# A change to a kernel

A Trainium2 kernel in raw Bass. Each change is traced through the code before it is run; then its result is given, and at the end why.

## The inputs

From the reference program:

~~~python
kernel_name = 'mk_gnn_resnorm_d4_gnn_r32_61b624'
~~~

The reference program's inputs, by name, type and shape:

~~~text
x: float32 [3125, 64]
src: int32 [100000]
dst: int32 [100000]
edge_attr_64: float32 [100000, 64]
edge_type_8: int32 [100000]
L0_gnn_W_self: float32 [64, 64]
L0_gnn_b_self: float32 [64]
L0_gnn_W: float32 [8, 64, 64]
L0_gnn_att_src: float32 [8, 64]
L0_gnn_att_dst: float32 [8, 64]
L0_gnn_bias: float32 [8, 64]
L1_gnn_weight1: float32 [64, 64]
L1_gnn_weight2: float32 [64, 64]
L2_gnn_W_msg: float32 [3, 64, 64]
L2_gnn_W_self: float32 [3, 64, 64]
L2_gnn_b: float32 [3, 64]
L3_gnn_u: float32 [16, 32]
L3_gnn_W1: float32 [128, 128]
L3_gnn_b1: float32 [128]
L3_gnn_W2: float32 [128, 128]
L3_gnn_b2: float32 [128]
L3_gnn_Wa: float32 [128, 224]
L3_gnn_ba: float32 [128]
L3_gnn_Wb: float32 [64, 128]
L3_gnn_bb: float32 [64]
~~~

## The kernel

This version passes the check below. Parts that the changes do not touch are left out, as marked.

~~~python
from contextlib import ExitStack
import concourse.bass as bass
from concourse import mybir
from concourse.alu_op_type import AluOpType as ALU
ACT = mybir.ActivationFunctionType
AX = mybir.AxisListType.X
F32 = mybir.dt.float32
BF16 = mybir.dt.bfloat16
F16 = mybir.dt.float16
I32 = mybir.dt.int32
U32 = mybir.dt.uint32
P = 128
# ... lines 13 to 21 left out
EC = -(-E // P)
EP = EC * P
GN = P // R
NG = PAD_NODE // GN + 1
GW = 208
B = 8
NB0 = -(-((E + (NG - 1) * (P - 1)) // P + -(-(EP - E) // P)) // (2 * B)) * 2
NB3 = -(-(EC + NT + 1) // (2 * B)) * 2
NV = P * B
CR = (EP + P) // (20 * P) * P
MW = 7
RW = MW + D
# ... lines 34 to 39 left out
CW = 512
DC = -(-NP // CW)
RING = 6
AW = NT * GN
SW = AW + NT
# ... lines 45 to 47 left out
HELD = 4
# ... lines 49 to 54 left out
        self.eng, self.sem, self.n = eng, sem, 0
# ... lines 56 to 114 left out
def edge_keys(nc, k):
    with Stage(nc) as c:
        def sb(name, shape, dt=F32):
            return c.enter_context(nc.sbuf_tensor(name, shape, dt))
        def sem(name):
            return c.semaphore(name)
# ... lines 121 to 130 left out
        low = sb("low", [P, 98 * 8])
        high_hot = sb("high_hot", [P, 98 * 8, 16], BF16)
        low_hot = sb("low_hot", [P, 98 * 8, 16], BF16)
        rec = sb("rec", [P, EC, MW])
# ... lines 135 to 141 left out
        loaded, key_step, hot_ready, hist_ready = sem("loaded"), sem("key_step"), sem("hot_ready"), sem("hist_ready")
# ... lines 143 to 149 left out
        def _(sp):
# ... lines 151 to 155 left out
            sp.dma_start(k.meta[0:EP, :].rearrange("(p j) c -> p j c", p=P), rec[:]).then_inc(rec_written, 16)
# ... lines 157 to 176 left out
        def _(dve):
# ... lines 178 to 183 left out
            v.memset(high[:, EC:], -1.0).then_inc(key_step, 1)
            step.n += 1
            step(v.tensor_copy(high[:, 0:EC], tmp_i[:]))
            v.memset(low[:, EC:], -1.0).then_inc(key_step, 1)
            step.n += 1
            step(v.scalar_tensor_tensor(low[:, 0:EC], high[:, 0:EC], -16.0, low[:, 0:EC], ALU.mult, ALU.add))
            v.tensor_tensor(high_hot[:], high[:].unsqueeze(2).to_broadcast([P, 784, 16]),
                            k.iota_row[:, 0:16].unsqueeze(1).to_broadcast([P, 784, 16]),
                            ALU.is_equal).then_inc(hot_ready, 1)
            v.tensor_tensor(low_hot[:], low[:].unsqueeze(2).to_broadcast([P, 784, 16]),
                            k.iota_row[:, 0:16].unsqueeze(1).to_broadcast([P, 784, 16]),
                            ALU.is_equal).then_inc(hot_ready, 1)
            v.tensor_copy(src_f[:], src_i[:]).then_inc(key_step, 1)
            v.tensor_copy(dst_f[:], dst_i[:]).then_inc(key_step, 1)
            v.tensor_copy(next_f[:], next_i[:]).then_inc(key_step, 1)
            step.n += 3
            step(v.tensor_copy(type_f[:], type_i[:]))
            v.scalar_tensor_tensor(rec[:, :, 0].bitcast(U32), src_f[:], float(R), type_f[:], ALU.mult,
                                   ALU.add).then_inc(key_step, 1)
            v.scalar_tensor_tensor(rec[:, :, 1], dst_f[:], float(R), type_f[:], ALU.mult,
                                   ALU.add).then_inc(key_step, 1)
            v.tensor_copy(rec[:, :, 2], src_f[:]).then_inc(key_step, 1)
            v.tensor_copy(rec[:, :, 3], dst_f[:]).then_inc(key_step, 1)
            v.tensor_single_scalar(tmp_i[:], src_i[:], 7, ALU.arith_shift_right).then_inc(key_step, 1)
# ... lines 208 to 211 left out
            v.scalar_tensor_tensor(rec[:, :, 4], k.group_f[:], 2.0 * P, rec[:, :, 4], ALU.mult, ALU.add).then_inc(key_step, 1)
# ... lines 213 to 247 left out
def schedule(nc, k):
    with Stage(nc) as c:
        def sb(name, shape, dt=F32):
            return c.enter_context(nc.sbuf_tensor(name, shape, dt))
        def sem(name):
            return c.semaphore(name)
        cnt = sb("cnt", [P, GW])
        cnt3 = sb("cnt3", [P, GW // 8])
        up_i = sb("up_i", [P, GW], I32)
# ... lines 257 to 264 left out
        table_i = sb("table_i", [P, 4, B], I32)
        start_i = sb("start_own", [P, 4], I32)
# ... lines 267 to 270 left out
        loaded, step_sem, ready, written = sem("sched_loaded"), sem("sched_step"), sem("table_ready"), sem("table_written")
        block = c.enter_context(nc.Block())
        @block.sync
        def _(sp):
            sp.dma_start(cnt[:], k.count_row.partition_broadcast(P)).then_inc(loaded, 16)
            sp.wait_ge(ready, 1)
            for i in range(4):
                sp.dma_start(k.visit_i[i, :].rearrange("(p j) -> p j", p=P), table_i[:, i, :]).then_inc(written, 16)
            for i in range(2):
                sp.dma_start(k.visit_f[i, 1:1 + NV].rearrange("(p j) -> p j", p=P), group[:, i, :]).then_inc(written, 16)
            sp.dma_start(k.start_i, start_i[:]).then_inc(written, 16)
            sp.dma_start(k.visit_f[:, 0:1], k.minus_one[0:2, :]).then_inc(written, 16)
            sp.wait_ge(written, 16 * 8)
        @block.vector
        def _(dve):
# ... lines 286 to 290 left out
            step(v.memset(scrap[:], float(SLOTS - 1)))
# ... lines 292 to 296 left out
            for i, (counts, w) in enumerate(((cnt, GW), (cnt3, GW // 8))):
                step(v.tensor_scalar(visits[:, 0:w], counts[:], float(P - 1), None, ALU.add))
# ... lines 299 to 302 left out
                step(v.scalar_tensor_tensor(short[:, 0:w], visits[:, 0:w], -float(P), counts[:], ALU.mult, ALU.add))
# ... lines 304 to 311 left out
                step(v.scalar_tensor_tensor(off[:, i, :], k.visit_col[:], float(P), off[:, i, :], ALU.mult, ALU.add))
                step(v.tensor_scalar(off[:, i, :], off[:, i, :], float(EP), None, ALU.min))
                step(v.tensor_scalar(group[:, i, :], group[:, i, :], float(NG if i == 0 else NT), None, ALU.min))
                step(v.tensor_copy(table_i[:, 2 * i, :], off[:, i, :]))
                step(v.tensor_copy(table_i[:, 2 * i + 1, :], group[:, i, :]))
                if i == 0:
                    step(v.tensor_scalar(scrap[:], ends[:], 0.0, float(SLOTS), ALU.is_equal, ALU.mult))
# ... lines 319 to 328 left out
                    step(v.scalar_tensor_tensor(part[:], since[:], float(B), part[:], ALU.is_lt, ALU.mult))
                    step(v.tensor_scalar(over[:, 0:1], part[:], -1.0, float(B), ALU.mult, ALU.add))
                    step(v.scalar_tensor_tensor(part[:], since[:], 1.0, part[:], ALU.add, ALU.mult))
                    step(v.tensor_scalar(over[:, 1:2], part[:], -1.0, float(B), ALU.mult, ALU.add))
                    step(v.tensor_scalar(part[:], since[:], float(B), None, ALU.is_ge))
                    step(v.scalar_tensor_tensor(part[:], group[:, 0, 0:1], float(NG), part[:], ALU.is_lt, ALU.mult))
                    step(v.tensor_scalar(since[:], first, -float(SLOTS), None, ALU.add))
                    step(v.tensor_tensor(over[:, 2:3], since[:], part[:], ALU.mult))
                    step(v.tensor_scalar(over[:, 2:3], over[:, 2:3], float(SLOTS - 1), None, ALU.add))
                    step(v.scalar_tensor_tensor(over[:, 3:4], group[:, 0, 0:1], float(GN), part[:], ALU.mult, ALU.mult))
                    step(v.tensor_copy(start_i[:], over[:]))
            v.tensor_copy(scrap[:, 0:1], zeros[:, 0:1]).then_inc(ready, 1)
def node_tables(nc, k):
    with Stage(nc) as c:
        def sb(name, shape, dt=F32):
            return c.enter_context(nc.sbuf_tensor(name, shape, dt))
        def sem(name):
            return c.semaphore(name)
# ... lines 347 to 350 left out
        rows = sb("rows", [P, 2, R, TW])
        score = sb("score", [P, NT, 2, R])
        tab = sb("tab", [100, 2, 2, P])
# ... lines 354 to 360 stand in the diff
        none = sb("none", [P, SW], F16)
        dst_rest = sb("dst_rest", [P, NV])
        h_ps = c.enter_context(nc.psum_tensor("h_ps", [P, 2, CW], F32))
        s_ps = c.enter_context(nc.psum_tensor("s_ps", [P, 2, CW], F32))
        v_ps = c.enter_context(nc.psum_tensor("v_ps", [P, 4, CW], F32))
        loaded, watt_ps, watt_ready = sem("tables_loaded"), sem("watt_ps"), sem("watt_ready")
# ... lines 367 to 370 left out
        v_loaded, none_ready = sem("v_loaded"), sem("none_ready")
        block = c.enter_context(nc.Block())
        @block.sync
        def _(sp):
            for dst, src in ((w_cat[:], k.w_cat), (w_t[:], k.w_t), (att[:, 0:R], k.att_src), (att[:, R:2 * R], k.att_dst),
                             (k.x_t[:], k.x_cols), (k.x_n[:], k.x_rows.rearrange("(t p) d -> p t d", p=P))):
                sp.dma_start(dst, src).then_inc(loaded, 16)
# ... lines 378 to 386 stand in the diff
                sp.wait_ge(h_copied, t + 1)
                sp.wait_ge(s_copied, t + 1)
                sp.dma_start(k.table[t * P * R:(t + 1) * P * R, :].rearrange("(p r) f -> p (r f)", r=R),
# ... lines 390 to 430 left out
        def _(dve):
# ... lines 432 to 437 left out
            for t in range(NT):
                dve.wait_ge(h_ready, t + 1)
                if t >= 2:
                    dve.wait_ge(row_written[t % 2], 16 * (t // 2))
# ... lines 442 to 448 stand in the diff
            step(v.tensor_copy(k.heavy_i[:], over_any[:]))
            step(v.tensor_scalar(hundred[:, 0:1], k.iota_p[:], 0.0, None, ALU.add))
            step(v.tensor_scalar(hundred[:, 1:2], k.iota_p[:], 100.0, None, ALU.add))
            for a in range(2):
                step(v.tensor_scalar(visit_hot[:, a, :], group_b[0:100, :], hundred[0:100, a:a + 1], None, ALU.is_equal))
# ... lines 454 to 460 stand in the diff
            v.tensor_tensor(k.self_v[:], v_ps[:, 0:2, :].rearrange("p i c -> p (i c)"), k.dst_v[:],
                            ALU.add).then_inc(by_visit_copied, 1)
# ... lines 463 to 467 left out
def group_records(nc, k):
    with Stage(nc) as c:
        def sb(name, shape, dt=F32):
            return c.enter_context(nc.sbuf_tensor(f"gr_{name}", shape, dt))
        def sem(name):
            return c.semaphore(f"gr_{name}")
# ... lines 474 to 481 left out
        place_i = sb("place_i", [P, 1], U32)
        rec = sb("rec", [P, RW])
        before = c.enter_context(nc.psum_tensor("gr_before", [P, CW], F32))
        column = c.enter_context(nc.psum_tensor("gr_column", [P, CW], F32))
        copied, masks_ready, step_sem, hot_ready = sem("copied"), sem("masks_ready"), sem("step"), sem("hot_ready")
        counted, place_ready, loaded, placed = sem("counted"), sem("place_ready"), sem("loaded"), sem("placed")
        passed, skipped, tail_copied = sem("passed"), sem("skipped"), sem("tail_copied")
# ... lines 489 to 494 left out
        def _(sp):
            with sp.If(disorder(mybir.EngineType.SP) > 0):
# ... lines 497 to 502 left out
                sp.dma_start(rec[:, 0:MW], meta[:, 0:MW]).then_inc(loaded, 16)
                sp.dma_start(rec[:, MW:RW], features[:, 0:D]).then_inc(loaded, 16)
                with sp.Fori(1, EC) as j:
                    sp.wait_ge(placed, j * 32)
                    sp.dma_start(rec[:, 0:MW], meta[:, bass.ds(j * MW, MW)]).then_inc(loaded, 16)
                    sp.dma_start(rec[:, MW:RW], features[:, bass.ds(j * D, D)]).then_inc(loaded, 16)
            with sp.Else():
                sp.sem_inc(skipped, 1)
        @block.gpsimd
        def _(pool):
            with pool.If(disorder(mybir.EngineType.Pool) > 0):
# ... lines 514 to 517 left out
                with pool.Fori(0, EC) as j:
                    pool.wait_ge(loaded, j * 32 + 32)
                    pool.wait_ge(place_ready, j + 1)
                    pool.sem_inc(passed, 1)
                    pool.indirect_dma_start(k.attr, bass.IndirectOffsetOnAxis(place_i[:, 0:1], 0), rec[:, MW:RW], None
                                            ).then_inc(placed, 16)
                    pool.indirect_dma_start(k.meta, bass.IndirectOffsetOnAxis(place_i[:, 0:1], 0), rec[:, 0:MW], None
                                            ).then_inc(placed, 16)
                pool.wait_ge(placed, 32 * EC)
            with pool.Else():
                pool.sem_inc(skipped, 1)
        @block.tensor
        def _(pe):
# ... lines 531 to 536 left out
            with pe.Else():
                pe.sem_inc(skipped, 1)
        @block.vector
        def _(dve):
# ... lines 541 to 543 left out
            def body(j, first):
                ch.wait()
                v.tensor_tensor(hot[:], k.group_f[:, bass.ds(j, 1)].to_broadcast([P, GW]), iota_group[:],
                                ALU.is_equal).then_inc(hot_ready, 1)
# ... lines 548 to 562 left out
            with dve.Else():
                dve.sem_inc(skipped, 1)
class Chain:
    def __init__(self, eng, sem):
        self.eng, self.sem, self.base, self.n = eng, sem, 0, 0
# ... lines 568 to 574 left out
    def step(self, ins):
        self(ins)
        self.wait()
class Turn:
    def __init__(self, o, it=None):
        self.o, self.it = o, it
    def __call__(self, per, more=0):
        return self.o * per + more if self.it is None else self.it * (RING * per) + (self.o * per + more)
    def round(self, d):
        r = (self.o + d) // RING
        return r if self.it is None else self.it + r
    def pairs(self, d):
        r = (self.o + d) // 2
        return r if self.it is None else self.it * (RING // 2) + r
    def has(self, d):
        return self.it is not None or 0 <= self.o + d < NB0
    def after(self, d):
        return self.o >= d
def turns(eng, first, step):
    for o in range(first, RING):
        step(Turn(o))
    whole = NB0 // RING - 1
    with eng.Fori(0, whole) as it:
        for o in range(RING):
            step(Turn(RING + o, it))
    for o in range(RING * (whole + 1), NB0 + 2):
        step(Turn(o))
def attention(nc, k):
    with Stage(nc) as c:
        def sb(name, shape, dt=F32):
            return c.enter_context(nc.sbuf_tensor(f"at_{name}", shape, dt))
        def ps(name, shape, dt=F32):
            return c.enter_context(nc.psum_tensor(name, shape, dt))
        def sem(name):
            return c.semaphore(f"at_{name}")
# ... lines 610 to 619 stand in the diff
        hit_t = sb("hit_t", [P, 2, B, P], BF16)
        top = sb("top", [P, 2, B])
        run = sb("run", [P, 2, B + 1])
# ... lines 623 to 637 left out
        near = ps("near_ps", [P, 2, CW])
        rec_loaded = [sem(f"rec_loaded{s}") for s in range(RING)]
        gathered = [sem(f"gathered{s}") for s in range(RING)]
        best_step, fade_step, zed_step, key_step = sem("best_step"), sem("fade_step"), sem("zed_step"), sem("key_step")
# ... lines 642 to 647 left out
                                                             sem("weight_asked"))
        weight_ready, hw_ready, sums_ready, acc_step = (sem("weight_ready"), sem("hw_ready"), sem("sums_ready"),
# ... lines 650 to 656 stand in the diff
        block = c.enter_context(nc.Block())
        PARTS = NB0 // RING - 1
        @block.sync
        def _(sp):
            def load(n, d):
                s = (n.o + d) % RING
                _, offs = nc.values_load_multi_w_load_instructions(
                    k.att_row[0:1, 0, bass.ds(n(B, d * B), B)], engines=[mybir.EngineType.SP],
                    min_val=0, max_val=EP, skip_runtime_bounds_check_because="clamped to the table's end")
                if n.after(RING - d):
                    sp.wait_ge(gathered[s], n.round(d) * (16 * B))
                    sp.sem_inc(passed, 1)
                    sp.wait_ge(hot_ready, n(1, d + 1 - RING))
                for u in range(B):
                    sp.dma_start(rec[:, s, u, :], k.meta[bass.ds(offs[u], P), :]).then_inc(rec_loaded[s], 16)
            def records(it, rows):
# ... lines 673 to 675 left out
                sp.dma_start(k.attr[bass.ds(to + it * CR, rows), :].rearrange("(p r) f -> p (r f)", p=P),
                             k.edge_attr[bass.ds(it * CR, rows), :].rearrange("(p r) f -> p (r f)", p=P)
                             ).then_inc(rec_written, 16)
            def step(n):
                if n.has(4):
                    load(n, 4)
                if n.it is not None and n.o == RING:
                    records(n.it, CR)
            for o in range(4):
                load(Turn(o), 0)
            sp.dma_start(k.acc[:], k.table[0:(NG + 1) * P, :].rearrange("(g k) f -> k g f", k=P)).then_inc(acc_loaded, 16)
# ... lines 687 to 693 left out
            sp.wait_ge(sums_zeroed, 128 * NACC)
            for s in range(2):
# ... lines 696 to 713 stand in the diff
        @block.scalar
        def _(act):
            a = nc.scalar
            def turned(n, d, h):
                s, half = (n.o + d) % 2, slice(4 * h, 4 * h + 4)
                act.wait_ge(masked_ready, n(2, 2 * d + h + 1))
                if h == 0 and n.after(2 - d):
# ... lines 721 to 723 left out
            def hits(n, h):
                s, half = n.o % 2, slice(4 * h, 4 * h + 4)
                if h == 0:
                    act.wait_ge(far_ready, n(1, 1))
                    if n.after(2):
# ... lines 729 to 731 left out
            def keep(n, d, i):
                if i == 0 and n.after(2 - d):
                    act.wait_ge(count_written[(n.o + d) % 2], n.pairs(d) * 16)
                act.wait_ge(near_ready, n(B, d * B + i + 1))
                a.copy(count[:, (n.o + d) % 2, i, 0:AW], near[:, (n.o + d) % 2, 0:AW]).then_inc(count_ready, 1)
            def store(n, d):
                act.wait_ge(count_ready, n(B, d * B + B))
                act.dma_start(k.slots[:, bass.ds(n(B, d * B), B), :], count[:, (n.o + d) % 2, 0:B]
                              ).then_inc(count_written[(n.o + d) % 2], 16)
            def step(n):
                if n.has(1):
                    keep(n, 1, 0)
                    keep(n, 1, 1)
                if n.has(-1):
                    act.wait_ge(weight_asked, n(1))
                    a.activation(weight[:, (n.o + 1) % 2], lz[:, (n.o + 1) % 2], ACT.Exp).then_inc(weight_ready, 1)
                if n.has(1):
                    keep(n, 1, 2)
                if n.has(0):
                    hits(n, 0)
                if n.has(1):
                    keep(n, 1, 3)
                if n.has(0):
                    act.wait_ge(fade_asked, n(1, 1))
                    a.activation(fade[:, n.o % 3], fade_in[:, n.o % 2], ACT.Exp).then_inc(fade_ready, 1)
                if n.has(1):
                    keep(n, 1, 4)
                if n.has(0):
                    hits(n, 1)
                if n.has(1):
                    keep(n, 1, 5)
                    turned(n, 1, 0)
                    keep(n, 1, 6)
                    turned(n, 1, 1)
                    keep(n, 1, 7)
                    store(n, 1)
            turns(act, -1, step)
        @block.tensor
        def _(pe):
            def scores(n, d, h):
                if h == 0:
                    pe.wait_ge(far_ready, n(1, d + 1))
                    if n.after(1 - d):
# ... lines 775 to 778 left out
            def picks(n, h):
                s = n.o % 2
                if h == 0:
                    pe.wait_ge(pick_ready, n(1, 1))
                    pe.wait_ge(hit_t_ready, n(2, 2))
                    if n.after(1):
# ... lines 785 to 789 left out
            def gather_sums(n, d, h):
                s = (n.o + d) % 2
                if h == 0:
                    pe.wait_ge(hw_ready, n(1, d + 1))
                    pe.wait_ge(hit_ready, n(2, 2 * d + 2))
                    if n.after(1 - d):
# ... lines 796 to 801 left out
            def carries(n, d):
                s, past = (n.o + d) % 2, (n.o + d + 1) % 2
                _, at = nc.values_load_multi_w_load_instructions(
                    k.start_row[0:1, bass.ds(n(1, d), 1), 0:2].rearrange("a p c -> a (p c)"),
                    engines=[mybir.EngineType.PE], min_val=0, max_val=B,
                    skip_runtime_bounds_check_because="a visit of a batch, or the zeros behind it")
                if n.after(1 - d):
                    pe.wait_ge(count_ready, n(B, d * B))
                    if n.after(2 - d):
                        pe.wait_ge(deg_added, n(1, d - 1))
                else:
                    pe.wait_ge(run_start, 5)
                for i in range(2):
                    pe.matmul(near[:, s, 0:SW], k.carry_by[:, i, :],
                              count[:, past, bass.ds(at[i], 1), :].rearrange("p i c -> p (i c)"), start=(i == 0), stop=False)
            def counts(n, d, i):
# ... lines 818 to 829 stand in the diff
                if n.has(1):
                    counts(n, 1, 1)
                if n.has(-2):
                    gather_sums(n, -2, 1)
                if n.has(1):
                    counts(n, 1, 2)
                    scores(n, 1, 0)
                    counts(n, 1, 3)
                    scores(n, 1, 1)
                    counts(n, 1, 4)
                if n.has(0):
                    picks(n, 0)
                if n.has(1):
                    counts(n, 1, 5)
                if n.has(0):
                    picks(n, 1)
                if n.has(1):
                    counts(n, 1, 6)
                    counts(n, 1, 7)
            turns(pe, -1, step)
        @block.vector
        def _(dve):
            v = nc.vector
            def pairs(n, d, u):
                return v.tensor_scalar(pair_hot[:, (n.o + d) % 2, u, 0:AW], k.iota_wide[:],
                                       rec[:, (n.o + d) % RING, u, 5:6], None, ALU.is_equal)
            def update(groups, n, d, u):
                a = k.acc[:, bass.ds(groups[u], 1), :].rearrange("p g f -> p (g f)")
                if n.after(1 - d) or u:
# ... lines 859 to 862 left out
            def step(n):
                here, back, next2, past = n.has(0), n.has(-1), n.has(2), n.has(-2)
                s, w = n.o % 2, (n.o + 1) % 2
                vis = bass.ds(n(B), B) if here else None
# ... lines 867 to 871 left out
                if n.has(1):
                    q = (n.o + 1) % RING
                    dve.wait_ge(gathered[q], (n.round(1) + 1) * (16 * B))
                    dve.wait_ge(key_step, n(3, 6))
                    if n.after(1):
                        dve.wait_ge(hit_ready, n(2))
                    v.scalar_tensor_tensor(far[:, w], miss[:, w].rearrange("p j u -> p u j"), -BIG, hs[:, q, :, D + 1:D + 2].to_broadcast([P, B, P]),
# ... lines 879 to 886 left out
                if back:
                    dve.wait_ge(zed_taken, n(1))
                    v.tensor_tensor(zed[:, w], hs[:, (n.o - 1) % RING, :, D + 1], drawn[:, w, :, 0], ALU.add).then_inc(zed_step, 1)
# ... lines 890 to 918 left out
                if next2:
                    m, q = n.o % 2, (n.o + 2) % RING
                    dve.wait_ge(rec_loaded[q], (n.round(2) + 1) * (16 * B))
                    if n.after(0):
# ... lines 923 to 929 stand in the diff
                    v.tensor_tensor(old[:, s], old[:, s], k.self_v[:, vis], ALU.max).then_inc(fade_step, 1)
                    dve.wait_ge(parts_step, n(4, 4))
# ... lines 932 to 936 left out
                if next2:
                    dve.wait_ge(key_step, n(3, 7))
                    v.tensor_tensor(miss[:, m], key[:, m].unsqueeze(1).to_broadcast([P, P, B]), k.iota_rep[:],
                                    ALU.not_equal).then_inc(key_step, 1)
                if here:
                    dve.wait_ge(fade_step, n(4, 4))
                    v.tensor_tensor(fade_in[:, s], lrelu_old[:, s], best[:, s], ALU.subtract).then_inc(fade_asked, 1)
# ... lines 944 to 952 stand in the diff
                if past:
                    groups = nc.values_load_multi_w_load_instructions(
                        k.att_row[0:1, 1, bass.ds(n(B, -2 * B), B)], engines=[mybir.EngineType.DVE],
# ... lines 956 to 958 left out
                for u in range(B):
# ... lines 960 to 965 left out
                    if back and u == 3:
                        dve.wait_ge(weight_ready, n(1))
                        v.tensor_tensor(hw[:, w], hs[:, (n.o - 1) % RING],
                                        weight[:, w].unsqueeze(2).to_broadcast([P, B, TW]), ALU.mult).then_inc(hw_ready, 1)
# ... lines 970 to 973 left out
            v.memset(count[:, :, 0:B, AW:SW], 0.0).then_inc(run_start, 1)
            v.tensor_copy(k.iota_rep[:], k.iota_row[:].unsqueeze(2).to_broadcast([P, P, B])).then_inc(run_start, 1)
# ... lines 976 to 981 left out
            dve.wait_ge(deg_added, NB0)
def finish_attention(nc, k):
    with Stage(nc) as c:
        def sb(name, shape, dt=F32):
            return c.enter_context(nc.sbuf_tensor(name, shape, dt))
        def sem(name):
            return c.semaphore(name)
# ... lines 989 to 997 left out
        loaded, fin_step, scaled, self_ready = sem("fin_loaded"), sem("fin_step"), sem("fin_scaled"), sem("self_ready")
# ... lines 999 to 1014 left out
        def _(dve):
# ... lines 1016 to 1019 left out
            for t in range(NT):
                a, b = t * per, min(t * per + per, groups)
                v.tensor_tensor(k.acc[:, a:b, 0:D], k.acc[:, a:b, 0:D],
                                inv[:, a:b].unsqueeze(2).to_broadcast([P, b - a, D]), ALU.mult).then_inc(scaled, 1)
# ... lines 1024 to 1032 left out
            step(v.tensor_tensor(k.pre[:], k.pre[:], bias_sum[:].unsqueeze(1).to_broadcast([P, NT, D]), ALU.add))
# ... lines 1034 to 1059 left out
        def sb(n, shape, dt=F32):
            return c.enter_context(nc.sbuf_tensor(f"{name}_{n}", shape, dt))
        def sem(n):
            return c.semaphore(f"{name}_{n}")
# ... lines 1064 to 1068 left out
        ln_step, var_ready, std_ready, normed, turned_ready, stored = (sem("step"), sem("var_ready"), sem("std_ready"),
                                                                       sem("normed"), sem("turned_ready"), sem("stored"))
# ... lines 1071 to 1137 left out
def neighbour_sum(nc, k, layer, order):
# ... lines 1139 to 1142 left out
    with Stage(nc) as c:
        def sb(n, shape, dt=F32):
            return c.enter_context(nc.sbuf_tensor(f"{name}_{n}", shape, dt))
        def sem(n):
            return c.semaphore(f"{name}_{n}")
# ... lines 1148 to 1161 left out
        step_sem, deg_asked, root_ready = sem("step"), sem("deg_asked"), sem("root_ready")
# ... lines 1163 to 1177 left out
        def _(sp):
# ... lines 1179 to 1183 left out
            def more(i, first):
# ... lines 1185 to 1189 left out
                sp.dma_start(extra[:].unsqueeze(1), k.slots[:, bass.ds(at, 1), 0:AW]).then_inc(extra_loaded, 16)
# ... lines 1191 to 1194 left out
            with sp.Else():
                sp.sem_inc(skipped, 1)
        @block.tensor
        def _(pe):
            def chunk_sums(i, q):
# ... lines 1200 to 1210 left out
                for t in range(NT):
                    if i == 0 and t % S == 0:
                        pe.wait_ge(v_ready, t // S + 1)
                    near = k.chunk[:, q % HELD, 1:1 + wide[1], t * GN:(t + 1) * GN]
# ... lines 1215 to 1235 left out
            def more(i, first):
# ... lines 1237 to 1240 left out
                for t in range(NT):
                    near = extra[:, t * GN:(t + 1) * GN]
# ... lines 1243 to 1253 left out
            with pe.Else():
                pe.sem_inc(skipped, 1)
# ... lines 1256 to 1281 left out
        def _(dve):
# ... lines 1283 to 1339 left out
            with dve.Else():
                dve.sem_inc(skipped, 1)
# ... lines 1342 to 1345 left out
def degree_layer(nc, k):
    with Stage(nc) as c:
        def sb(n, shape, dt=F32):
            return c.enter_context(nc.sbuf_tensor(f"deg_{n}", shape, dt))
        def sem(n):
            return c.semaphore(f"deg_{n}")
# ... lines 1352 to 1358 left out
        zeroed, loaded, turned_ready, inner_ready = sem("zeroed"), sem("loaded"), sem("turned"), sem("inner_ready")
# ... lines 1360 to 1397 left out
        def _(dve):
# ... lines 1399 to 1411 left out
            for b in range(4):
                t0, t1 = 7 * b, min(7 * b + 7, NT)
                part = turned[:, b, 0:(t1 - t0) * M].rearrange("p (t m) -> p t m", m=M)
                step(v.tensor_tensor(k.pre[:, t0:t1, :], part[:, :, 0:D],
                                     root[:, t0:t1].unsqueeze(2).to_broadcast([P, t1 - t0, D]), ALU.mult))
# ... lines 1417 to 1420 left out
        def sb(n, shape, dt=F32):
            return c.enter_context(nc.sbuf_tensor(f"lin{i}_{n}", shape, dt))
        def sem(n):
            return c.semaphore(f"lin{i}_{n}")
# ... lines 1425 to 1428 left out
        loaded, prod_ready, x_ready, turned_ready, x_copied = (sem("loaded"), sem("prod_ready"), sem("x_ready"),
                                                               sem("turned_ready"), sem("x_copied"))
# ... lines 1431 to 1472 left out
def edge_tables(nc, k):
    with Stage(nc) as c:
        def sb(n, shape, dt=F32):
            return c.enter_context(nc.sbuf_tensor(f"et_{n}", shape, dt))
        def sem(n):
            return c.semaphore(f"et_{n}")
        w1a = sb("w1a", [D, H])
        rest = sb("rest", [P, 2, 4, H])
        b2 = sb("b2", [3, H])
# ... lines 1482 to 1487 stand in the diff
        @block.sync
        def _(sp):
            sp.dma_start(w1a[:], k.w1a).then_inc(loaded, 16)
            sp.dma_start(b2[:], k.b2_rows).then_inc(loaded, 16)
# ... lines 1492 to 1500 stand in the diff
        @block.vector
        def _(dve):
# ... lines 1503 to 1505 left out
            for q in range(7):
# ... lines 1507 to 1509 left out
                src = y_ps[:, q, 0:w * H].rearrange("p (t h) -> p t h", h=H)
                step(v.tensor_copy(k.y[:, t0:t1, 0], src))
# ... lines 1512 to 1518 stand in the diff
            step(v.tensor_tensor(b2_part[:, 2], b2_rest[:], b2_part[:, 1], ALU.subtract))
            step(v.tensor_scalar(b2_sum[:], b2_part[:, 0], k.ident[0:3, 0:1], None, ALU.mult))
# ... lines 1521 to 1525 left out
def edge_loop(nc, k):
    with Stage(nc) as c:
        def sb(n, shape, dt=F32):
            return c.enter_context(nc.sbuf_tensor(f"el_{n}", shape, dt))
        def ps(n, shape, dt=F32):
            return c.enter_context(nc.psum_tensor(f"el_{n}", shape, dt))
        def sem(n):
            return c.semaphore(f"el_{n}")
        rec = sb("rec", [P, 2, B, D])
        pair = sb("pair", [P, 2, B, 2])
        ends = sb("ends", [P, 2, B, 2])
        near = sb("near", [P, 2, B])
        miss = sb("miss", [P, 2, B, P], BF16)
        hit_t = sb("hit_t", [P, 2, B, P], BF16)
        low = sb("low", [P, 2, B])
# ... lines 1541 to 1543 left out
        later = sb("later", [P, 2, B])
        place = sb("place", [P, 2, B])
        idx = sb("idx", [P, 4, 4], U32)
# ... lines 1547 to 1556 left out
        rec_loaded = [sem(f"rec_loaded{s}") for s in range(2)]
        added = [sem(f"added{a}") for a in range(NACC)]
        step_sem, ends_ready, miss_ready, miss_t_ready, hit_t_ready = (sem("step"), sem("ends_ready"), sem("miss_ready"),
                                                                       sem("miss_t_ready"), sem("hit_t_ready"))
        src_t_ready, join_ready, ea_ready, ea_copied = (sem("src_t_ready"), sem("join_ready"), sem("ea_ready"),
                                                        sem("ea_copied"))
        h1_ready, h1_done, h2_ready, h2_done, sum_ready, rows_ready, passed = (
            sem("h1_ready"), sem("h1_done"), sem("h2_ready"), sem("h2_done"), sem("sum_ready"), sem("rows_ready"),
            sem("passed"))
# ... lines 1566 to 1569 left out
        def _(sp):
            def body(it, first):
                for s in range(2):
                    _, offs = nc.values_load_multi_w_load_instructions(
                        k.visit_row[0:1, 0, bass.ds(it * (2 * B) + s * B, B)], engines=[mybir.EngineType.SP],
                        min_val=0, max_val=EP, skip_runtime_bounds_check_because="clamped to the table's end")
# ... lines 1576 to 1578 left out
                    for u in range(B):
                        sp.dma_start(rec[:, s, u, :], k.attr[bass.ds(offs[u], P), :]).then_inc(rec_loaded[s], 16)
                        sp.dma_start(pair[:, s, u, :], k.meta[bass.ds(offs[u], P), 2:4]).then_inc(rec_loaded[s], 16)
# ... lines 1582 to 1585 left out
        def _(pool):
            def body(it, first):
                for j in range(4):
                    pool.wait_ge(rows_ready, it * 4 + (j + 1))
                    pool.sem_inc(passed, 1)
                    for a in range(NACC):
                        if not (first and j == 0):
                            pool.wait_ge(added[a], it * 64 + 16 * j)
                            pool.sem_inc(passed, 1)
                        pool.indirect_dma_start(k.sums_flat[a], bass.IndirectOffsetOnAxis(idx[:, j, a:a + 1], 0),
# ... lines 1596 to 1602 left out
        def _(pe):
            def turn_ends(m, s, first):
# ... lines 1605 to 1613 left out
                for u in range(B):
                    t = pe.transpose(src_t[:, u, :], ends[:, s, u, 0:1].to_broadcast([P, P]), k.ident[:])
                t.then_inc(src_t_ready, 1)
            def turn_features(q, j, loads, first):
                s, h = (j // 2) % 2, j % 2
                if h == 0:
                    pe.wait_ge(rec_loaded[s], loads)
                if not first:
                    pe.wait_ge(ea_copied, q)
                pe.sem_inc(passed, 1)
                for u in range(4):
                    t = pe.transpose(ea_ps[0:D, u * P:(u + 1) * P], rec[:, s, 4 * h + u, :], k.ident[:])
                t.then_inc(ea_ready, 1)
            def tiles_of(m):
                return nc.values_load_multi_w_load_instructions(
                    k.visit_row[0:1, 1, bass.ds(m * B, B)], engines=[mybir.EngineType.PE],
# ... lines 1630 to 1744 left out
        def _(dve):
            v = nc.vector
            ch = Chain(dve, step_sem)
            def ends_of(m, s, loads, first):
                dve.wait_ge(rec_loaded[s], loads)
# ... lines 1750 to 1754 left out
                v.tensor_tensor(miss[:, s], near[:, s].unsqueeze(2).to_broadcast([P, B, P]),
                                k.iota_row[:].unsqueeze(1).to_broadcast([P, B, P]), ALU.not_equal).then_inc(miss_ready, 1)
# ... lines 1757 to 1804 left out
def node_update(nc, k):
    with Stage(nc) as c:
        def sb(n, shape, dt=F32):
            return c.enter_context(nc.sbuf_tensor(f"nu_{n}", shape, dt))
        def sem(n):
            return c.semaphore(f"nu_{n}")
# ... lines 1811 to 1817 left out
        ps = c.enter_context(nc.psum_tensor("nu_ps", [P, 7, CW], F32))
        ps_u = c.enter_context(nc.psum_tensor("nu_ps_u", [P, CW], F32))
        loaded, w_loaded, step_sem, mean_ready, turned, u_ready, ba_ready = (
            sem("loaded"), sem("w_loaded"), sem("step"), sem("mean_ready"), sem("turned"), sem("u_ready"), sem("ba_ready"))
# ... lines 1822 to 1862 left out
        def _(dve):
# ... lines 1864 to 1872 left out
            v.tensor_tensor(part[:, 0], part[:, 0], share[:].unsqueeze(2).to_broadcast([P, NT, H]),
# ... lines 1874 to 1885 left out
def gnn_stack_kernel(nc, x_rows, x_cols, src, dst, edge_type, edge_attr, w_cat, w_t, att_src, att_dst,
# ... lines 1887 to 1898 left out
    k.slots = dram("slots", [P, SLOTS, SW], F16)
# ... lines 1900 to 1903 left out
    k.visit_i = dram("visit_i", [4, NV], I32)
    k.start_i = dram("start_i", [P, 4], I32)
    k.visit_f = dram("visit_f", [2, NV + 1])
    k.table = dram("table", [NP * R, TW])
    k.score_row = dram("score_row", [2, NP * R])
    with ExitStack() as c:
        def sb(name, shape, dt=F32):
            return c.enter_context(nc.sbuf_tensor(name, shape, dt))
# ... lines 1912 to 1915 left out
        k.iota_rep = sb("iota_rep", [P, P, B], F16)
        k.iota_low = sb("iota_low", [P, P], F16)
        k.iota_wide = sb("iota_wide", [P, AW], F16)
        k.carry_by = sb("carry_by", [P, 2, P], F16)
# ... lines 1920 to 1929 left out
        k.unsorted_i = sb("unsorted_i", [1, 1], I32)
        k.aside_i = sb("aside_i", [1, 1], I32)
        k.zero_f = sb("zero_f", [P, 16])
        k.out_deg = sb("out_deg", [P, NT])
        k.final_row = sb("final_row", [1, GW + 8], I32)
        k.start_row = sb("start_row", [1, P, 4], I32)
        k.minus_past = sb("minus_past", [P, GW])
        k.heavy_i = sb("heavy_i", [1, 1], I32)
        k.x_n = sb("x_n", [P, NT, D])
# ... lines 1939 to 1946 stand in the diff
            k.zero = sb0("zero", [P, ZW])
            with ExitStack() as ck:
# ... lines 1949 to 1954 left out
            with ExitStack() as c1:
                def sb1(name, shape, dt=F32):
                    return c1.enter_context(nc.sbuf_tensor(name, shape, dt))
                k.self_v = sb1("self_v", [P, NV])
                k.dst_v = sb1("dst_v", [P, NV])
                k.dst_parts = sb1("dst_parts", [P, 3, NV], BF16)
                k.fresh = sb1("fresh", [P, NV])
                k.group_v = sb1("group_v", [P, NV])
                k.att_row = sb1("att_row", [1, 2, NV], I32)
# ... lines 1964 to 1967 left out
        with ExitStack() as c2:
# ... lines 1969 to 1973 left out
            k.chunk = sb2("chunk", [P, HELD, CG + 1, AW], F16)
# ... lines 1975 to 1987 left out
        with ExitStack() as c3:
            def sb3(name, shape, dt=F32):
                return c3.enter_context(nc.sbuf_tensor(name, shape, dt))
            k.y = sb3("y", [P, NT + 1, 3, H], BF16)
            k.w1b = sb3("w1b", [D, H])
            k.w2 = sb3("w2", [H, H])
# ... lines 1994 to 1999 stand in the diff
        layernorm(nc, k, "ln3", out=out)
def layout(i):
    import numpy as np
# ... lines 2003 to 2033 left out
~~~

## The check

Each version is built for the chip and then run in the instruction-level simulator with its race detector on. The run must end, and the outputs must be finite and agree with the reference within bounds. A version can fail by a data race, a semaphore race, a deadlock, NaN or inf, wrong values, a read of memory that it has not written, or a refusal by the build. The simulator fills memory that was never written with NaN and refuses most reads of bytes that still belong to an earlier tile.

## Change 1, to the kernel above

~~~diff
--- before.py
+++ after.py
@@ -354,7 +354,6 @@
         group_b = sb("group_b", [P, NV])
         prev_b = sb("prev_b", [P, NV])
         visit_hot = sb("visit_hot", [100, 2, NV])
-        tile_f = sb("tile_f", [P, NV])
         hundred = sb("hundred", [P, 2])
         over_row = sb("over_row", [1, P])
         over_any = sb("over_any", [1, 1])
@@ -378,9 +377,7 @@
             sp.wait_ge(none_ready, 1)
             sp.dma_start(group_b[:], k.visit_f[0, 1:1 + NV].partition_broadcast(P)).then_inc(v_loaded, 16)
             sp.dma_start(prev_b[:], k.visit_f[0, 0:NV].partition_broadcast(P)).then_inc(v_loaded, 16)
-            sp.dma_start(tile_f[:], k.visit_f[1, 1:1 + NV].partition_broadcast(P)).then_inc(v_loaded, 16)
             sp.dma_start(k.att_row[:], k.visit_i[0:2, :].rearrange("(a i) c -> a i c", a=1)).then_inc(v_loaded, 16)
-            sp.dma_start(k.visit_row[:], k.visit_i[2:4, :].rearrange("(a i) c -> a i c", a=1)).then_inc(v_loaded, 16)
             sp.dma_start(k.start_row[:], k.start_i.rearrange("(a p) c -> a p c", a=1)).then_inc(v_loaded, 16)
             sp.dma_start(k.slots[:, SLOTS - 1, :], none[:]).then_inc(v_loaded, 16)
             for t in range(NT):
@@ -442,7 +439,7 @@
                 v.tensor_copy(score[:, t], s_ps[:, t % 2, 0:2 * R].rearrange("p (w r) -> p w r", w=2)).then_inc(ones_ready, 1)
                 v.tensor_copy(rows[:, t % 2, :, D + 1:TW],
                               s_ps[:, t % 2, 0:R].unsqueeze(2)).then_inc(s_copied, 1)
-            dve.wait_ge(v_loaded, 16 * 7)
+            dve.wait_ge(v_loaded, 16 * 5)
             step(v.tensor_copy(over_row[:], k.start_row[:, :, 2]))
             step(v.tensor_scalar(over_row[:], over_row[:], float(SLOTS - 1), None, ALU.is_lt))
             step(v.tensor_reduce(over_any[:], over_row[:], AX, ALU.max))
@@ -454,7 +451,6 @@
             step(v.tensor_tensor(k.fresh[:], group_b[:], prev_b[:], ALU.not_equal))
             step(v.tensor_scalar(k.fresh[:], k.fresh[:], -BIG, None, ALU.mult))
             step(v.tensor_copy(k.group_v[:], group_b[:]))
-            step(v.tensor_scalar(k.tile_base[:], tile_f[:], float(P), None, ALU.mult))
             dve.wait_ge(by_visit_ready, 1)
             v.tensor_copy(k.dst_v[:], v_ps[:, 2:4, :].rearrange("p i c -> p (i c)")).then_inc(by_visit_copied, 1)
             dve.wait_ge(by_visit_copied, 1)
@@ -610,10 +606,10 @@
         rec = sb("rec_s", [P, RING, B, MW])
         hs = sb("hs", [P, RING, B, TW])
         key = sb("key", [P, 2, B], F16)
-        low = sb("low_at", [P, 2, B])
+        low = sb("low_at", [P, 3, B])
         miss = sb("miss", [P, 2, P, B], F16)
         far = sb("far", [P, 2, B, P])
-        low_hot = sb("src_low_hot", [P, 2, B, P], F16)
+        low_hot = sb("src_low_hot", [P, 3, B, P], F16)
         pair_hot = sb("pair_hot", [P, 2, B, SW], F16)
         count = sb("count_s", [P, 2, B + 1, SW], F16)
         hit = sb("hit", [P, 2, B, P])
@@ -650,7 +646,7 @@
                                                         sem("acc_step"))
         near_ready, count_ready, count_written = (sem("near_ready"), sem("count_ready"),
                                                   [sem("count_written0"), sem("count_written1")])
-        deg_added = sem("deg_added")
+        deg_added, low_ready = sem("deg_added"), sem("low_ready")
         iota_ready, run_start, passed = sem("iota_ready"), sem("run_start"), sem("passed")
         acc_loaded, sums_zeroed, rec_written = sem("acc_loaded"), sem("sums_zeroed"), sem("records_written")
         iota_high = sb("iota_high", [P, NT])
@@ -696,18 +692,33 @@
                 sp.wait_ge(count_written[s], 16 * (NB0 // 2))
         @block.gpsimd
         def _(pool):
+            def low_of(n, d, u):
+                m = nc.gpsimd.tensor_scalar(low_hot[:, (n.o + d) % 3, u, :], k.iota_low[:],
+                                            low[:, (n.o + d) % 3, u:u + 1], None, ALU.is_equal)
+                if u == B - 1:
+                    m.then_inc(low_ready, 1)
             def step(n):
-                if not n.has(0):
-                    return
                 s = n.o % RING
-                pool.wait_ge(rec_loaded[s], (n.round(0) + 1) * (16 * B))
-                if n.after(RING):
-                    pool.wait_ge(hw_ready, n(1, 1 - RING))
-                pool.sem_inc(passed, 1)
+                later = n.has(-2)
+                if later:
+                    pool.wait_ge(key_step, n(3, -4))
+                    pool.sem_inc(passed, 1)
+                if n.has(0):
+                    pool.wait_ge(rec_loaded[s], (n.round(0) + 1) * (16 * B))
+                    if n.after(RING):
+                        pool.wait_ge(hw_ready, n(1, 1 - RING))
+                    pool.sem_inc(passed, 1)
+                if later and n.after(5):
+                    pool.wait_ge(near_ready, n(B, -4 * B))
+                    pool.sem_inc(passed, 1)
                 for u in range(B):
-                    pool.indirect_dma_start(hs[:, s, u, :], None, k.table,
-                                            bass.IndirectOffsetOnAxis(rec[:, s, u, 0:1].bitcast(U32), 0)
-                                            ).then_inc(gathered[s], 16)
+                    if n.has(0):
+                        pool.indirect_dma_start(hs[:, s, u, :], None, k.table,
+                                                bass.IndirectOffsetOnAxis(rec[:, s, u, 0:1].bitcast(U32), 0)
+                                                ).then_inc(gathered[s], 16)
+                for u in range(B):
+                    if later:
+                        low_of(n, -2, u)
             nc.gpsimd.iota(iota_high[:], [[1, NT]], base=0, channel_multiplier=0,
                            allow_small_or_imprecise_dtypes=True).then_inc(iota_ready, 1)
             turns(pool, 0, step)
@@ -818,12 +829,13 @@
                 s = (n.o + d) % 2
                 if i:
                     pe.wait_ge(count_ready, n(B, d * B + i))
-                pe.matmul(near[:, s, 0:SW], low_hot[:, s, i, :], pair_hot[:, s, i, :], start=False,
+                pe.matmul(near[:, s, 0:SW], low_hot[:, (n.o + d) % 3, i, :], pair_hot[:, s, i, :], start=False,
                           stop=True, skip_group_check=(i > 0)).then_inc(near_ready, 1)
             def step(n):
                 if n.has(1):
                     carries(n, 1)
                     pe.wait_ge(hot_ready, n(1, 2))
+                    pe.wait_ge(low_ready, n(1, 2))
                     counts(n, 1, 0)
                 if n.has(-2):
                     gather_sums(n, -2, 0)
@@ -923,7 +935,7 @@
                         dve.wait_ge(near_ready, n(B, B))
                     v.scalar_tensor_tensor(key[:, m], k.group_v[:, bass.ds(n(B, 2 * B), B)], -float(P), rec[:, q, :, 1],
                                            ALU.mult, ALU.add).then_inc(key_step, 1)
-                    v.scalar_tensor_tensor(low[:, m], k.group_v[:, bass.ds(n(B, 2 * B), B)], -2.0 * P, rec[:, q, :, 4],
+                    v.scalar_tensor_tensor(low[:, (n.o + 2) % 3], k.group_v[:, bass.ds(n(B, 2 * B), B)], -2.0 * P, rec[:, q, :, 4],
                                            ALU.mult, ALU.add).then_inc(key_step, 1)
                 if here:
                     dve.wait_ge(fade_step, n(4, 2))
@@ -944,9 +956,6 @@
                 if next2:
                     v.tensor_tensor(pair_hot[:, m, :, AW:SW], rec[:, q, :, 6].unsqueeze(2).to_broadcast([P, B, NT]),
                                     iota_high[:].unsqueeze(1).to_broadcast([P, B, NT]), ALU.is_equal)
-                    dve.wait_ge(key_step, n(3, 8))
-                    v.tensor_tensor(low_hot[:, m], low[:, m].unsqueeze(2).to_broadcast([P, B, P]),
-                                    k.iota_low[:].unsqueeze(1).to_broadcast([P, B, P]), ALU.is_equal)
                 if here:
                     dve.wait_ge(count_ready, n(B, B))
                     v.tensor_tensor(k.out_deg[:], k.out_deg[:], near[:, s, AW:SW], ALU.add).then_inc(deg_added, 1)
@@ -1482,6 +1491,7 @@
         b2_part = sb("b2_part", [3, 3, H], BF16)
         b2_rest = sb("b2_rest", [3, H])
         b2_sum = sb("b2_sum", [3, H])
+        tile_f = sb("tile_f", [P, NV])
         y_ps = c.enter_context(nc.psum_tensor("y_ps", [P, 7, CW], F32))
         loaded, y_ready, step_sem = sem("loaded"), sem("y_ready"), sem("step")
         block = c.enter_context(nc.Block())
@@ -1492,9 +1502,11 @@
             sp.dma_start(k.w1b[:], k.w1b_in).then_inc(loaded, 16)
             sp.dma_start(k.w2[:], k.w2_in).then_inc(loaded, 16)
             sp.dma_start(k.b1[:], k.b1_in).then_inc(loaded, 16)
+            sp.dma_start(tile_f[:], k.visit_f[1, 1:1 + NV].partition_broadcast(P)).then_inc(loaded, 16)
+            sp.dma_start(k.visit_row[:], k.visit_i[2:4, :].rearrange("(a i) c -> a i c", a=1)).then_inc(loaded, 16)
         @block.tensor
         def _(pe):
-            pe.wait_ge(loaded, 80)
+            pe.wait_ge(loaded, 112)
             for t in range(NT):
                 pe.matmul(y_ps[:, t // 4, (t % 4) * H:(t % 4 + 1) * H], k.x_t[:, t * P:(t + 1) * P], w1a[:],
                           start=True, stop=True).then_inc(y_ready, 1)
@@ -1512,7 +1524,8 @@
                 step(v.tensor_tensor(rest[:, q % 2, 0:w], src, k.y[:, t0:t1, 0], ALU.subtract))
                 step(v.tensor_copy(k.y[:, t0:t1, 1], rest[:, q % 2, 0:w]))
                 step(v.tensor_tensor(k.y[:, t0:t1, 2], rest[:, q % 2, 0:w], k.y[:, t0:t1, 1], ALU.subtract))
-            dve.wait_ge(loaded, 80)
+            dve.wait_ge(loaded, 112)
+            step(v.tensor_scalar(k.tile_base[:], tile_f[:], float(P), None, ALU.mult))
             step(v.tensor_copy(b2_part[:, 0], b2[:]))
             step(v.tensor_tensor(b2_rest[:], b2[:], b2_part[:, 0], ALU.subtract))
             step(v.tensor_copy(b2_part[:, 1], b2_rest[:]))
@@ -1939,8 +1952,6 @@
         k.pre = sb("pre", [P, NT, D])
         k.eps = sb("eps", [P, 1])
         k.x_t = sb("x_t", [D, NP])
-        k.visit_row = sb("visit_row", [1, 2, NV], I32)
-        k.tile_base = sb("tile_base", [P, NV])
         with ExitStack() as c0:
             def sb0(name, shape, dt=F32):
                 return c0.enter_context(nc.sbuf_tensor(name, shape, dt))
@@ -1994,6 +2005,8 @@
             k.b1 = sb3("b1", [H, 1])
             k.b2_parts = sb3("b2_parts", [3, 4, H], BF16)
             k.ones_b = sb3("ones_b", [3, P], BF16)
+            k.visit_row = sb3("visit_row", [1, 2, NV], I32)
+            k.tile_base = sb3("tile_base", [P, NV])
             edge_tables(nc, k)
             edge_loop(nc, k)
         node_update(nc, k)
~~~

### Trace

1. Hunks in order.
- `node_tables`: `tile_f` [P, NV] goes, with its DMA, the `visit_row` DMA and the `tile_base` multiply. The DVE wait goes from `16 * 7` to `16 * 5`.
- `attention` buffers: `low` and `low_hot` go from 2 to 3 slots. New semaphore `low_ready`.
- Pool: new `low_of`, and a step that gathers batch n and makes `low_hot` for batch n-2.
- PE: `counts` reads slot `(n.o + d) % 3`, and there is a new wait on `low_ready`.
- DVE: `low` is written at `(n.o + 2) % 3`. The wait `key_step, n(3, 8)` and the DVE `low_hot` compare go.
- `edge_tables`: gains `tile_f`, two DMAs, waits of 112 and the `tile_base` multiply.
- Allocation: `visit_row` and `tile_base` move from the outer scope to `sb3`.

2. `v_loaded`. The printed increments were `group_b`, `prev_b`, `tile_f`, `att_row`, `visit_row`, `start_row` and `slots`: seven. Two go, five remain, 80 in all. `dve.wait_ge(v_loaded, 16 * 5)` needs exactly the full 80, so no partial DMA counts mix into it. Lines 390 to 430 are left out, so another waiter there cannot be checked.

3. `loaded` in `edge_tables`. `w1a`, `b2`, `w1b`, `w2` and `b1` give 80. `tile_f` and `visit_row` make it 112. PE and DVE both wait for 112, the whole sum. The multiply reads `tile_f` after `dve.wait_ge(loaded, 112)` and writes `k.tile_base` through `step`. The same DVE wait covers `k.visit_row`, which SP and PE of `edge_loop` read in the next stage. The DRAM rows come from `schedule`, which ends with `sp.wait_ge(written, 16 * 8)` for 4 + 2 + 1 + 1 DMAs, and no printed line writes `visit_i` or `visit_f` afterwards. Names and shapes are unchanged.

4. Does anything read `k.visit_row` or `k.tile_base` outside c3? The printed reads of `k.visit_row` are in `edge_loop`. `attention` reads `k.att_row`, allocated in c1. `node_update` follows c3, and its body is largely left out; no printed line of it names either buffer.

5. Space. `attention` grows by 8·128·2 = 2048 bytes and 32 bytes per partition, and the outer scope shrinks by NV·4 = 4096 and 2·NV·4 = 8192, with NV = 1024. That is a net fall. `edge_loop` holds the same two buffers as before. `edge_tables` gains 4096 bytes beside `rest` and small tiles, whereas `edge_loop`, in the same scope, holds `miss` and `hit_t` at 4096 each and much more. `node_tables` loses its own `tile_f` too. No growth at the likely peak.

6. Does the count in `pool.wait_ge(key_step, n(3, -4))` match? DVE adds three per batch b: `key` reaches 3b+1, `low` 3b+2, `miss` 3b+3. With b = n-2, 3(n-2)+2 = 3n-4. At n = 2 the wait is 2, the moment `low` of batch 0 lands. At n = 6 it is 14 = 3·4+2. In the loop, `it * 18 + (n.o * 3 - 4)` gives the same number. Only DVE raises `key_step`, so no other increment can stand in.

7. Slots modulo 3. The loop body covers RING = 6 turns starting at RING; 6 is a multiple of 3, so `(n.o + d) % 3` equals the true batch modulo 3. DVE writes batch n+2 at `(n.o + 2) % 3`, Pool reads and writes batch n-2 at `(n.o - 2) % 3`, PE reads batch n+1 at `(n.o + 1) % 3`. For batch 4: DVE turn 2 gives 1, Pool turn 6 gives 1, PE turn 3 gives 1. They agree.

8. Can Pool overwrite `low_hot` while PE reads it? Batch n-2 takes the slot of batch n-5. `near_ready` rises by 8 per batch; `n(B, -4 * B)` = 8(n-4) means batches 0 to n-5 are finished. First reuse is batch 3, at n = 5, which `n.after(5)` admits with a wait of 8. At n = 6 the wait is 16, batches 0 and 1. The reads precede the writes.

9. Can PE read too early? `low_ready` rises once per batch, on u = 7. `n(1, 2)` = n+2 is batches 0 to n+1. Seven earlier Pool compares carry no increment. The Trainium skill states that GpSimd is strict FIFO per Q7 core and an instruction completes only when all eight cores have. Each core therefore finishes its share of u = 0..6 before u = 7, and the semaphore covers all. The cross-core staleness warning does not bite, because each compare reads and writes the same partitions and none consumes another's output.

10. Can DVE overwrite `low` under Pool? At turn n it writes batch n+2 over batch n-1. Just before stands `dve.wait_ge(near_ready, n(B, B))`, under `n.after(0)`: counts up to batch n finished, PE having waited `low_ready` for batch n, hence Pool's compare of n-1 is over. First reuse is n = 1, which the guard covers. Turns -2, -1 and 0 fill slots 0, 1 and 2 fresh.

11. What did the removed `key_step, n(3, 8)` wait protect? It ordered `low` before the DVE compare, which is gone. The `rec` slot read by `low` is refilled by SP after `hot_ready`, whose increment is among left-out lines. `pairs` reads `rec` without an increment of its own, and VectorE is strict FIFO, so a later completion covers the earlier read. Besides, `far` waits `key_step, n(3, 6)` next turn. Nothing else printed leans on it.

12. Is there a cycle? PE turn m needs `low_hot` of batch m+1, made in Pool turn m+3. That turn needs `key_step` of batch m+1 (DVE turn m-1), `rec_loaded` of batch m+3 (SP turn m-1, which needs `gathered` and `hot_ready` of batch m-3), `hw_ready` at m-2, thus batch m-3 (DVE turn m-2), and `near_ready` of batch m-2 (PE turn m-3). All are strictly earlier than PE turn m. DVE turn n waits `near_ready` and `count_ready` of batch n: PE turn n-1, ACT turn n-1, Pool turn n+2, DVE turns n-1, n-2 and n-3, SP turn n-2. Also earlier. At the start, SP preloads batches 0 to 3, so Pool turns 0 to 3 have their records.

13. The tail. `turns` runs to NB0+1; at NB0 and NB0+1 `has(0)` is false and `has(-2)` true, so batches NB0-2 and NB0-1 are compared and PE's last wait, NB0, is met. DVE's `deg_added, NB0` follows.

14. Legality and values. The compare has an fp16 row `k.iota_low`, an fp32 [P, 1] scalar and an fp16 SBUF output; no PSUM operand touches Pool. It is the same equality as before. `k.iota_low` may be written in left-out DVE lines near `run_start`; those stand before DVE's turns, so Pool's wait on `key_step` follows them too.

15. Weighing. No printed line yields a fault. The riskiest access is Pool's reuse of the `low_hot` slot, closed by `pool.wait_ge(near_ready, n(B, -4 * B))`; next is the DVE rewrite of `low`, closed by `near_ready, n(B, B)`. Left-out waits and readers are the remaining doubt. The forecast is a pass.

Verdict before the run: it passes the check (chance of passing: 84 in 100).

### Result

The version passed the check. It also gave the right result on a Trainium2 chip.

## Why change 1 passed

A near version deadlocked:

~~~text
DeadlockException: Deadlock detected!
simulate(): machine quiescent with 46 timeline(s) still parked — deadlock:
  core 0 I-1554: parked on SemWait { wait: SyncWait { sync_type: semaphore, id: 106, ant_name: Some("at_gathered0"), wait_mode: sem_ge_imm, wait_value: Some(128), wait_reg: None }, receive_overhead_ns: 0 }
  core 0 I-2278: parked on SemWait { wait: SyncWait { sync_type: semaphore, id: 115, ant_name: Some("at_key_step"), wait_mode: sem_ge_imm, wait_value: Some(5), wait_reg: None }, receive_overhead_ns: 35 }
[cut]
~~~

From that version to this one:

~~~diff
--- before.py
+++ after.py
@@ -700,5 +700,5 @@
             def step(n):
                 s = n.o % RING
-                later = n.has(-2) and (n.it is not None or n.o >= 4)
+                later = n.has(-2)
                 if later:
                     pool.wait_ge(key_step, n(3, -4))
@@ -717,12 +717,9 @@
                                                 bass.IndirectOffsetOnAxis(rec[:, s, u, 0:1].bitcast(U32), 0)
                                                 ).then_inc(gathered[s], 16)
+                for u in range(B):
                     if later:
                         low_of(n, -2, u)
             nc.gpsimd.iota(iota_high[:], [[1, NT]], base=0, channel_multiplier=0,
                            allow_small_or_imprecise_dtypes=True).then_inc(iota_ready, 1)
-            for o in range(2):
-                pool.wait_ge(key_step, 3 * o + 2)
-                for u in range(B):
-                    low_of(Turn(o), 0, u)
             turns(pool, 0, step)
         @block.scalar
~~~

The place most easily broken is where Pool waits for keys relative to its gathers. At turn n, `pool.wait_ge(key_step, n(3, -4))` stands ahead of the gather of batch n and asks for `low` of batch n-2, written in DVE turn n-4. At its head that DVE turn waits on `gathered[q]` for batch n-3, which Pool issued three turns earlier, so the circle never closes. The rule comes from the code: Pool may wait only for keys whose DVE turn needs gathers already issued.

The near version broke it. Before `turns(pool, 0, step)` it ran `pool.wait_ge(key_step, 3 * o + 2)` for o = 0 and 1, thus 2 and then 5. Value 2 comes from DVE turn -2. Value 5 needs `low` of batch 1 in turn -1, where DVE first waits `gathered[0]` for 128; Pool issues those gathers only in turn 0, behind the prologue. The message shows Pool's end, `at_key_step` at 5. It names no engine for `at_gathered0` at 128: DVE waits for that value in turn -1, and so does SP before it loads batch 6 into record slot 0. Either wait lacks the same gathers of batch 0. With `later = n.has(-2)`, Pool turn 3 asks for 5 after gathers 0 to 2 are issued.

Slot reuse is held by `near_ready, n(B, -4 * B)` on Pool and `near_ready, n(B, B)` on DVE.

The trace in hindsight. The forecast was right. Steps 6, 8, 9 and 10 carried it: 3n-4, 8(n-4), n+2 and 8(n+1) all recount. Step 12 is incomplete: for DVE it lists `near_ready` and `count_ready` of batch n but not the wait on `gathered` of batch n+1, the edge on which the near version stuck; traced, it leads to Pool turn n+1, which is earlier. Step 11's claim about the increments of `pairs` rested on left-out callers. Steps 2, 4 and 14 also leaned on left-out lines. The pass in the simulator settles those doubts for its check, and the correct chip run agrees for that run.

To carry over. When work keyed on another engine's output moves onto the queue that issues gathers, check at the first turns that each new wait's producer needs only gathers already issued ahead of that wait, including the waits at the head of the producer's turn.
